# Reassigning the PSUM banks of the cross-attention output-projection tiles, with the matching waits on the tensor engine

A Trainium2 kernel in raw Bass, reviewed for correctness before it was run.

## The reference

~~~python
import numpy as np
import jax
import jax.numpy as jnp
def _softmax(x, axis=-1):
    return jax.nn.softmax(x, axis=axis)
def _gelu(x):
    return jax.nn.gelu(x, approximate=True)
def _silu(x):
    return jax.nn.silu(x)
def _sigmoid(x):
    return jax.nn.sigmoid(x)
def _layernorm(x, axis=-1, eps=1e-05):
    m = jnp.mean(x, axis=axis, keepdims=True)
    v = jnp.var(x, axis=axis, keepdims=True)
    return (x - m) / jnp.sqrt(v + eps)
def _scatter_add(tgt, idx, src, axis=0):
    return tgt.at[idx].add(src)
def _segment_sum(src, seg, n):
    return jax.ops.segment_sum(src, seg, n)
kernel_name = 'mk_decoder_preln_d1_seqx_r8_1fa57f'
def setup_inputs(seed: int=0):
    np.random.seed(seed)
    _w = jnp.asarray
    def _rec_inputs():
        import jax
        import jax.numpy as jnp
        _rk = jax.random.key(seed)
        x = 7.22e-05 + 1 * jax.random.normal(jax.random.fold_in(_rk, 1), (8, 128, 512), jnp.float32)
        _lenS = 128 - jax.random.randint(jax.random.fold_in(_rk, 7), (8,), 0, max(1, 128 // 4) + 1, jnp.int32)
        _lenS2 = 128 - jax.random.randint(jax.random.fold_in(_rk, 8), (8,), 0, max(1, 128 // 4) + 1, jnp.int32)
        _ctx_4096P = jax.random.normal(jax.random.fold_in(_rk, 11), (8, 16, 512), jnp.float32)
        _ctx_4096c = jax.random.dirichlet(jax.random.fold_in(_rk, 511), 0.3 * jnp.ones((16,), jnp.float32), (8, 128))
        _ctx_4096t = jnp.einsum('bsk,bkd->bsd', _ctx_4096c, _ctx_4096P)
        _ctx_4096t = _ctx_4096t * jax.lax.rsqrt(jnp.mean(jnp.square(_ctx_4096t)) + 1e-12) * 0.953939
        ctx_4096 = 4.13588e-05 + 0.999923 * (_ctx_4096t + 0.3 * jax.random.normal(jax.random.fold_in(_rk, 611), (8, 128, 512), jnp.float32))
        _validS = jnp.arange(128)[None, :] < _lenS[:, None]
        _validS2 = jnp.arange(128)[None, :] < _lenS2[:, None]
        _causal = jnp.tril(jnp.ones((128, 128), dtype=bool))
        mask_BxSxS2_bk0 = jnp.logical_not(jnp.broadcast_to(_validS2[:, None, :], (8, 128, 128)))
        return (x, ctx_4096, mask_BxSxS2_bk0)
    x, ctx_4096, mask_BxSxS2_bk0 = _rec_inputs()
    def _L0_attn_setup():
        import jax, jax.numpy as jnp
        import numpy as np
        import math
        DIM, NH, NKV, HD = (512, 32, 8, 128)
        BLOCK, NBLK, TOPK = (32, 128, 16)
        def apply_rope(x, cos, sin):
            b, l, h, d = x.shape
            xr = x.reshape(b, l, h, d // 2, 2)
            xe, xo = (xr[..., 0], xr[..., 1])
            c = cos[None, :, None, :]
            s = sin[None, :, None, :]
            oe = xe * c - xo * s
            oo = xe * s + xo * c
            return jnp.stack([oe, oo], axis=-1).reshape(b, l, h, d)
        key = jax.random.key(seed)
        ks = jax.random.split(key, 8)
        x = jax.random.normal(ks[0], (1, 1, DIM), dtype=jnp.float32)
        start_pos = 512
        inv_freq = 1.0 / 500000.0 ** (np.arange(0, HD, 2, dtype=np.float32) / HD)
        ang = np.float32(start_pos) * inv_freq
        freqs_cos = jnp.asarray(np.cos(ang))[None, :]
        freqs_sin = jnp.asarray(np.sin(ang))[None, :]
        sc = 0.02
        wq = jax.random.normal(ks[1], (NH * HD, DIM), dtype=jnp.float32) * sc
        wk = jax.random.normal(ks[2], (NKV * HD, DIM), dtype=jnp.float32) * sc
        wv = jax.random.normal(ks[3], (NKV * HD, DIM), dtype=jnp.float32) * sc
        wo = jax.random.normal(ks[4], (DIM, NH * HD), dtype=jnp.float32) * sc
        k_cache = jax.random.normal(ks[5], (NBLK, BLOCK, NKV, HD), dtype=jnp.float32)
        v_cache = jax.random.normal(ks[6], (NBLK, BLOCK, NKV, HD), dtype=jnp.float32)
        block_idx = jnp.sort(jax.random.randint(ks[7], (TOPK,), 0, NBLK, dtype=jnp.int32))
        return {'x': x, 'freqs_cos': freqs_cos, 'freqs_sin': freqs_sin, 'wq': wq, 'wk': wk, 'wv': wv, 'wo': wo, 'k_cache': k_cache, 'v_cache': v_cache, 'block_idx': block_idx}
    _L0_attn_all = _L0_attn_setup()
    _L0_attn_in = {k: v for k, v in _L0_attn_all.items() if k in ('freqs_cos', 'freqs_sin', 'wq', 'wk', 'wv', 'wo', 'k_cache', 'v_cache', 'block_idx')}
    del _L0_attn_all
    def _L0_xattn_setup():
        import jax, jax.numpy as jnp
        import numpy as np
        B, LQ, LK, D, H, DH = (2, 128, 128, 512, 32, 128)
        EPS = 1e-05
        def _rmsnorm(x, weight):
            var = jnp.mean(jnp.square(x), axis=-1, keepdims=True)
            return x * jax.lax.rsqrt(var + EPS) * weight
        key = jax.random.key(seed)
        ks = jax.random.split(key, 8)
        scale = 0.02
        return {'hidden_states': jax.random.normal(ks[0], (B, LQ, D), jnp.float32), 'key_value_states': jax.random.normal(ks[1], (B, LK, D), jnp.float32), 'attention_mask': jax.random.randint(ks[2], (B, LQ, LK), 0, 2) > 0, 'position_bias': jax.random.normal(ks[3], (H, LQ, LK), jnp.float32), 'ln_weight': jnp.ones((D,), jnp.float32), 'w_q': jax.random.normal(ks[4], (H * DH, D), jnp.float32) * scale, 'w_k': jax.random.normal(ks[5], (H * DH, D), jnp.float32) * scale, 'w_v': jax.random.normal(ks[6], (H * DH, D), jnp.float32) * scale, 'w_out': jax.random.normal(ks[7], (D, H * DH), jnp.float32) * scale}
    _L0_xattn_all = _L0_xattn_setup()
    _L0_xattn_in = {k: v for k, v in _L0_xattn_all.items() if k in ('position_bias', 'ln_weight', 'w_q', 'w_k', 'w_v', 'w_out')}
    del _L0_xattn_all
    def _L0_ffn_setup():
        import jax, jax.numpy as jnp
        import numpy as np
        D_MODEL = 512
        D_FF = 4 * D_MODEL
        B, S = (2, 256)
        key = jax.random.key(seed)
        kx, k1, kb1, k2, kb2 = jax.random.split(key, 5)
        s1 = 1.0 / np.sqrt(D_MODEL)
        s2 = 1.0 / np.sqrt(D_FF)
        return {'x': jax.random.normal(kx, (B, S, D_MODEL), dtype=jnp.float32), 'W1': jax.random.normal(k1, (D_MODEL, D_FF), dtype=jnp.float32) * s1, 'b1': jax.random.normal(kb1, (D_FF,), dtype=jnp.float32) * 0.01, 'W2': jax.random.normal(k2, (D_FF, D_MODEL), dtype=jnp.float32) * s2, 'b2': jax.random.normal(kb2, (D_MODEL,), dtype=jnp.float32) * 0.01}
    _L0_ffn_all = _L0_ffn_setup()
    _L0_ffn_in = {k: v for k, v in _L0_ffn_all.items() if k in ('W1', 'b1', 'W2', 'b2')}
    del _L0_ffn_all
    return {'x': x, 'ctx_4096': ctx_4096, 'mask_BxSxS2_bk0': mask_BxSxS2_bk0, 'L0_attn_freqs_cos': _L0_attn_in['freqs_cos'], 'L0_attn_freqs_sin': _L0_attn_in['freqs_sin'], 'L0_attn_wq': _L0_attn_in['wq'], 'L0_attn_wk': _L0_attn_in['wk'], 'L0_attn_wv': _L0_attn_in['wv'], 'L0_attn_wo': _L0_attn_in['wo'], 'L0_attn_k_cache': _L0_attn_in['k_cache'], 'L0_attn_v_cache': _L0_attn_in['v_cache'], 'L0_attn_block_idx': _L0_attn_in['block_idx'], 'L0_xattn_position_bias': _L0_xattn_in['position_bias'], 'L0_xattn_ln_weight': _L0_xattn_in['ln_weight'], 'L0_xattn_w_q': _L0_xattn_in['w_q'], 'L0_xattn_w_k': _L0_xattn_in['w_k'], 'L0_xattn_w_v': _L0_xattn_in['w_v'], 'L0_xattn_w_out': _L0_xattn_in['w_out'], 'L0_ffn_W1': _L0_ffn_in['W1'], 'L0_ffn_b1': _L0_ffn_in['b1'], 'L0_ffn_W2': _L0_ffn_in['W2'], 'L0_ffn_b2': _L0_ffn_in['b2']}
def reference(x, ctx_4096, mask_BxSxS2_bk0, L0_attn_freqs_cos, L0_attn_freqs_sin, L0_attn_wq, L0_attn_wk, L0_attn_wv, L0_attn_wo, L0_attn_k_cache, L0_attn_v_cache, L0_attn_block_idx, L0_xattn_position_bias, L0_xattn_ln_weight, L0_xattn_w_q, L0_xattn_w_k, L0_xattn_w_v, L0_xattn_w_out, L0_ffn_W1, L0_ffn_b1, L0_ffn_W2, L0_ffn_b2):
    import jax
    import jax.numpy as jnp
    def _L0_attn_ref(x, freqs_cos, freqs_sin, wq, wk, wv, wo, k_cache, v_cache, block_idx):
        import jax, jax.numpy as jnp
        import numpy as np
        import math
        DIM, NH, NKV, HD = (512, 32, 8, 128)
        BLOCK, NBLK, TOPK = (32, 128, 16)
        def apply_rope(x, cos, sin):
            b, l, h, d = x.shape
            xr = x.reshape(b, l, h, d // 2, 2)
            xe, xo = (xr[..., 0], xr[..., 1])
            c = cos[None, :, None, :]
            s = sin[None, :, None, :]
            oe = xe * c - xo * s
            oo = xe * s + xo * c
            return jnp.stack([oe, oo], axis=-1).reshape(b, l, h, d)
        b, l, _ = x.shape
        n_rep = NH // NKV
        q = (x @ wq.T).reshape(b, l, NH, HD)
        k = (x @ wk.T).reshape(b, l, NKV, HD)
        v = (x @ wv.T).reshape(b, l, NKV, HD)
        q = apply_rope(q, freqs_cos, freqs_sin)
        k = apply_rope(k, freqs_cos, freqs_sin)
        k_sel = k_cache[block_idx].reshape(-1, NKV, HD)
        v_sel = v_cache[block_idx].reshape(-1, NKV, HD)
        k_full = jnp.concatenate([k_sel, k[0]], axis=0)
        v_full = jnp.concatenate([v_sel, v[0]], axis=0)
        k_full = jnp.repeat(k_full.transpose(1, 0, 2)[None], n_rep, axis=1)
        v_full = jnp.repeat(v_full.transpose(1, 0, 2)[None], n_rep, axis=1)
        qh = q.transpose(0, 2, 1, 3)
        scores = jnp.einsum('bhld,bhtd->bhlt', qh, k_full) / math.sqrt(HD)
        attn = jax.nn.softmax(scores, axis=-1)
        out = jnp.einsum('bhlt,bhtd->bhld', attn, v_full)
        out = out.transpose(0, 2, 1, 3).reshape(b, l, NH * HD)
        return out @ wo.T
    def _L0_xattn_ref(hidden_states, key_value_states, attention_mask, position_bias, ln_weight, w_q, w_k, w_v, w_out):
        import jax, jax.numpy as jnp
        import numpy as np
        B, LQ, LK, D, H, DH = (2, 128, 128, 512, 32, 128)
        EPS = 1e-05
        def _rmsnorm(x, weight):
            var = jnp.mean(jnp.square(x), axis=-1, keepdims=True)
            return x * jax.lax.rsqrt(var + EPS) * weight
        x = _rmsnorm(hidden_states, ln_weight)
        b, lq, _ = x.shape
        lk = key_value_states.shape[1]
        h_q = (x @ w_q.T).reshape(b, lq, H, DH)
        h_k = (key_value_states @ w_k.T).reshape(b, lk, H, DH)
        h_v = (key_value_states @ w_v.T).reshape(b, lk, H, DH)
        score = jnp.einsum('bqhd,bkhd->bhqk', h_q, h_k)
        score = score + position_bias[None]
        m = attention_mask[:, None]
        score = jnp.where(m, score, -jnp.inf)
        score = jax.nn.softmax(score, axis=-1)
        score = jnp.where(m, score, 0.0)
        attn = jnp.einsum('bhqk,bkhd->bqhd', score, h_v).reshape(b, lq, H * DH)
        out = attn @ w_out.T
        return hidden_states + out
    def _L0_ffn_ref(x, W1, b1, W2, b2):
        import jax, jax.numpy as jnp
        import numpy as np
        D_MODEL = 512
        D_FF = 4 * D_MODEL
        B, S = (2, 256)
        orig_shape = x.shape
        flat_x = x.reshape(-1, D_MODEL)
        h = jax.nn.gelu(flat_x @ W1 + b1)
        y = h @ W2
        y = jnp.nan_to_num(y, nan=0.0, posinf=0.0, neginf=0.0)
        return y.reshape(orig_shape) + b2
    x = x + _L0_attn_ref(_layernorm(x, axis=-1), L0_attn_freqs_cos, L0_attn_freqs_sin, L0_attn_wq, L0_attn_wk, L0_attn_wv, L0_attn_wo, L0_attn_k_cache, L0_attn_v_cache, L0_attn_block_idx)
    x = x + _L0_xattn_ref(_layernorm(x, axis=-1), ctx_4096, mask_BxSxS2_bk0, L0_xattn_position_bias, L0_xattn_ln_weight, L0_xattn_w_q, L0_xattn_w_k, L0_xattn_w_v, L0_xattn_w_out)
    x = x + _L0_ffn_ref(_layernorm(x, axis=-1), L0_ffn_W1, L0_ffn_b1, L0_ffn_W2, L0_ffn_b2)
    return x
_drawn_inputs = setup_inputs
def setup_inputs(seed=0):
    import zlib
    import numpy as np
    out = dict(_drawn_inputs(seed))
    spreads = {'L0_xattn_ln_weight': (1.0, 0.6)}
    factors = {'L0_attn_freqs_cos': 2.672,
     'L0_attn_freqs_sin': 3.798,
     'L0_attn_wk': 8.0,
     'L0_attn_wv': 5.979,
     'L0_ffn_b1': 36.181,
     'L0_ffn_b2': 25.298,
     'L0_attn_k_cache': 8.0,
     'L0_attn_v_cache': 8.0}
    for name, (base, spread) in spreads.items():
        noise = np.random.default_rng([zlib.crc32(name.encode()), seed]).standard_normal(out[name].shape)
        drawn = base * np.exp(spread * noise) if base else spread * noise
        out[name] = jnp.asarray(drawn.astype(out[name].dtype))
    for name, factor in factors.items():
        out[name] = (out[name] * factor).astype(out[name].dtype)
    return out
~~~

## The kernel before

This version passed the check below.

Parts that the change does not touch are left out, as marked.

~~~python
from contextlib import ExitStack
import concourse.bass as bass
from concourse import mybir
F32 = mybir.dt.float32
F32R = mybir.dt.float32r
U8 = mybir.dt.uint8
I32 = mybir.dt.int32
ALU = mybir.AluOpType
ACT = mybir.ActivationFunctionType
AX_X = mybir.AxisListType.X
P = 128
B, D = 8, 512
C = D // P
TOK = B * P
HALF = TOK // 2
NH, NKV = 32, 8
REP = NH // NKV
TOPK, BLOCK, NBLK = 16, 32, 128
T = TOPK * BLOCK + P
KT = T // P
KB = T // BLOCK
TH = T // 2
FF = 4 * D
NF = FF // P
UNITS = 2 * NH
FUNITS = 2 * NF
SCALE = float(P) ** -0.5
EPS = 1e-5
NEG = -1e30
def decoder_layer(nc, x, ctxT, mask, fcos, fsin, wq, wk, wv, wo, kc, vc, bidx,
                  xbias, lnw, xwq, xwk, xwv, xwo, w1, b1, w2, b2, out):
    with ExitStack() as ctx:
        def sb(stack, name, shape, dt=F32):
            return stack.enter_context(nc.sbuf_tensor(name, shape, dt))
        def pair(stack, name, shape):
            return sb(stack, name + "_hi", shape, F32R), sb(stack, name + "_lo", shape, F32R)
        def sem(name):
            return ctx.enter_context(nc.semaphore(name))
# ... lines 39 to 103 left out
        with ExitStack() as ph:
            w1_raw = sb(ph, "w1_raw", [P, 2, C, P])
            w1_hi, w1_lo = pair(ph, "w1", [P, 2, C, P])
            w2_raw = sb(ph, "w2_raw", [P, 2, D])
            w2_hi, w2_lo = pair(ph, "w2", [P, 2, D])
            b1_sb = sb(ph, "b1_sb", [P, 2])
            b2_sb = sb(ph, "b2_sb", [P, D])
            hid = sb(ph, "hid", [P, 2, HALF])
            hid_hi, hid_lo = pair(ph, "hid", [P, 2, HALF])
            xn3 = sb(ph, "xn3", [P, B, D])
            yacc = sb(ph, "yacc", [P, B, D])
            finite = sb(ph, "finite", [P, B, D], I32)
            ysum = sb(ph, "ysum", [P, B, D])
        bank = ctx.enter_context(nc.psum_tensor("bank", [P, 8, 512], F32))
        s_x = [sem(f"x_in{b}") for b in range(B)]
        s_rope_in, s_idx_in = sem("rope_in"), sem("idx_in")
        s_kcache, s_vcache = sem("kcache_in"), sem("vcache_in")
        s_kvraw = [sem(f"kvraw_in{i}") for i in range(2)]
        s_ident = sem("ident_made")
        s_dve, s_pool = sem("dve_chain"), sem("pool_chain")
        L = {}
        for p in (1, 2, 3):
            for e in ("stat", "sqrt", "xn", "tr", "hi", "lo"):
                L[p, e] = sem(f"ln{p}_{e}")
        s_rope = sem("rope_made")
        s_kvhi, s_kvlo, s_kvmm, s_knew, s_ktr, s_kvev = (sem(n) for n in (
            "kv_hi_made", "kv_lo_made", "kv_product", "knew_roped", "knew_transposed", "kv_evacuated"))
        s_wqraw = [sem(f"wqraw_in{i}") for i in range(2)]
        s_woraw = [sem(f"woraw_in{i}") for i in range(2)]
        a_rot1, c_r1, c_s1 = sem("a_rot_products"), sem("c_reciprocal"), sem("c_score_hi")
        a = {n: sem("a_" + n) for n in (
            "Khi", "Klo", "Vhi", "Vlo", "rot", "wqhi", "wqlo", "wohi", "wolo", "S", "max", "exp", "tr",
            "pThi", "pTlo", "pv", "oThi", "oTlo", "q", "qhi", "qlo", "rinv", "wo", "y")}
        s_ctx, s_mask, s_lnw = [sem(f"ctx_in{i}") for i in range(2)], sem("mask_in"), sem("lnw_in")
        s_y0, s_xb = sem("yacc_cleared"), sem("residual_and_bias")
        s_chi, s_clo, s_neg, s_any = sem("ctx_hi_made"), sem("ctx_lo_made"), sem("negmask_made"), sem("anykey_made")
        s_xraw = {n: [sem(f"x{n}raw_in{i}") for i in range(2)] for n in ("q", "k", "o", "bias")}
        s_xvraw = sem("xvraw_in")
        c = {n: sem("c_" + n) for n in (
            "qwhi", "qwlo", "kwhi", "kwlo", "vwhi", "vwlo", "owhi", "owlo", "comb", "S", "score", "max", "exp",
            "tr", "pThi", "pTlo", "pv", "ohi", "osum", "oThi", "oTlo", "q", "qhi", "qlo", "k", "khi", "klo", "v", "vhi", "vlo",
            "rinv", "wo", "y", "res")}
        s_w1raw = [sem(f"w1raw_in{i}") for i in range(2)]
        s_w2raw = [sem(f"w2raw_in{i}") for i in range(2)]
        s_b = sem("b2_in")
        s_b1 = [sem(f"b1_in{i}") for i in range(2)]
        f = {n: sem("f_" + n) for n in (
            "w1hi", "w1lo", "w2hi", "w2lo", "h", "gelu", "hhi", "hlo", "y", "acc", "sum", "finite", "fin")}
        s_out = sem("out_written")
        S_bank = [bank[:, 2 * i:2 * i + 2, 0:TH] for i in range(2)]
        T_bank = [bank[:, 4 + i, :] for i in range(2)]
        O_bank, M_bank = bank[:, 6, :], bank[:, 7, :]
        XS_bank = bank[:, 0:2, :].rearrange("p b (t n) -> p (b t) n", t=2)
        XO_bank = bank[:, 2:4, :].rearrange("p b (t n) -> p (b t) n", t=2)
        XT_bank, XQ_bank, XK_bank, XV_bank = (bank[:, i, :] for i in (2, 4, 5, 6))
        XW_bank = [bank[:, i, :] for i in (7, 7, 1, 7)]
        H_bank = [bank[:, i, :] for i in range(2)]
        Y_bank = [bank[:, 2 + i, :] for i in range(4)]
        def ln_bank(p, b):
            return b if p == 3 else b % 4
        LAST1 = 4 * UNITS
        block = ctx.enter_context(nc.Block())
        @block.sync
        def _(sp):
            sp.dma_start(rope[:, 0, 0:64], fcos.partition_broadcast(P)).then_inc(s_rope_in, 16)
            sp.dma_start(rope[:, 1, 0:64], fsin.partition_broadcast(P)).then_inc(s_rope_in, 16)
            sp.dma_start(idx_sb[:, :], bidx).then_inc(s_idx_in, 16)
            for b in range(4):
                sp.dma_start(xacc[:, b, :], x[b]).then_inc(s_x[b], 16)
            for h in range(2):
                sp.dma_start(wq_raw[:, h], wq[h]).then_inc(s_wqraw[h], 16)
            kv_src = [wk[0], wk[1], wv[0], wv[1]]
            sp.dma_start(kv_raw[:, 0], kv_src[0]).then_inc(s_kvraw[0], 16)
            for b in range(4, B):
                sp.dma_start(xacc[:, b, :], x[b]).then_inc(s_x[b], 16)
            sp.dma_start(kv_raw[:, 1], kv_src[1]).then_inc(s_kvraw[1], 16)
            sp.wait_ge(s_idx_in, 16)
            for t in range(TOPK):
                blk = sp.value_load(idx_sb[0:1, t:t + 1], min_val=0, max_val=NBLK - 1)
                sp.dma_start(K_all[:, t], kc[bass.ds(blk, 1)].rearrange("a d g t -> (a d) g t"))\
                  .then_inc(s_kcache, 16)
                r = BLOCK * (t % (P // BLOCK))
                sp.dma_start(V_all[r:r + BLOCK, t // (P // BLOCK), :],
                             vc[bass.ds(blk, 1)].rearrange("a t n -> (a t) n")).then_inc(s_vcache, 16)
            for m in range(2, 4):
                sp.wait_ge(s_kvhi, m - 1)
                sp.wait_ge(s_kvlo, m - 1)
                sp.dma_start(kv_raw[:, m % 2], kv_src[m]).then_inc(s_kvraw[m % 2], 16)
            for h in range(2):
                sp.dma_start(wo_raw[:, h], wo[h]).then_inc(s_woraw[h], 16)
            sp.wait_ge(a["rot"], 1)
            sp.dma_start(wq_raw[:, 0], wq[2]).then_inc(s_wqraw[0], 16)
            def a_load(it, u):
                if u % 2:
                    return
                h, hp = it * 4 + u // 2, (u // 2) % 2
                if not isinstance(h, int) or h + 3 < NH:
                    sp.wait_ge(a["rot"], h + 2)
                    sp.dma_start(wq_raw[:, (hp + 1) % 2],
                                 wq[bass.ds(h + 3, 1)].rearrange("a p c n -> (a p) c n"))\
                      .then_inc(s_wqraw[(hp + 1) % 2], 16)
                if not isinstance(h, int) or h + 2 < NH:
                    sp.wait_ge(a["wohi"], h + 1)
                    sp.wait_ge(a["wolo"], h + 1)
                    sp.dma_start(wo_raw[:, hp], wo[bass.ds(h + 2, 1)].rearrange("a p n -> (a p) n"))\
                      .then_inc(s_woraw[hp], 16)
            a_load(0, 0)
            with sp.Fori(0, 7) as it:
                for u in range(1, 9):
                    a_load(it, u)
            for u in range(1, 8):
                a_load(7, u)
            for ch in range(C):
                if ch == 0:
                    sp.wait_ge(a["Vlo"], NH // 2)
                    sp.dma_start(xwv_raw[:, :, :], xwv[0]).then_inc(s_xvraw, 16)
                elif ch >= 2:
                    sp.wait_ge(s_clo, ch - 1)
                sp.dma_start(c_raw[:, ch % 2, :], ctxT[:, ch, :]).then_inc(s_ctx[ch % 2], 16)
# ... lines 223 to 237 left out
            def c_load(it, u):
# ... lines 239 to 242 left out
                if not static or h + 2 < NH:
                    for n, raw, src in (("q", xwq_raw, xwq), ("k", xwk_raw, xwk), ("o", xwo_raw, xwo)):
                        sp.wait_ge(c[n + "whi"], h + 1)
                        sp.wait_ge(c[n + "wlo"], h + 1)
                        src2 = src[bass.ds(h + 2, 1)]
                        src2 = src2.rearrange("a p c n -> (a p) c n") if n != "o" else src2.rearrange("a p n -> (a p) n")
                        sp.dma_start(raw[:, hp], src2).then_inc(s_xraw[n][hp], 16)
                    sp.wait_ge(c["comb"], 2 * h + 2)
# ... lines 251 to 262 left out
            for u in range(1, 8):
                c_load(14, u)
            sp.wait_ge(c["k"], UNITS)
            sp.dma_start(b2_sb[:, :], b2.partition_broadcast(P)).then_inc(s_b, 16)
            for h in range(2):
# ... lines 268 to 297 left out
        def _(pool):
# ... lines 299 to 321 left out
            def split_wq(h, hp, loads, first=False):
                rotate(None if first else h, hp, loads).then_inc(a_rot1, 1)
                pool.wait_ge(a_rot1, h + 1)
                g.tensor_tensor(wq_rot[:, :, :], wq_cos[:, :, :], wq_sin[:, :, :], ALU.add).then_inc(a["rot"], 1)
# ... lines 326 to 335 left out
            def a_step(it, u):
# ... lines 337 to 339 left out
                if u % 2 == 1 and (not isinstance(h, int) or h + 1 < NH):
                    split_lo(wo_lo[:, 1 - hp], wo_raw[:, 1 - hp], wo_hi[:, 1 - hp], a["wohi"], h + 1, a["wolo"])
                if isinstance(h, int) and UNITS - 6 <= it * 8 + u < UNITS - 2:
                    ch = it * 8 + u - (UNITS - 6)
                    split_lo(cT_lo[:, ch, :], c_raw[:, ch % 2, :], cT_hi[:, ch, :], s_chi, ch, s_clo)
            a_step(0, 0)
# ... lines 346 to 365 left out
            def c_step(it, u):
                n = it * 4 + u
                h, hp = it * 2 + u // 2, (u // 2) % 2
                static = isinstance(h, int)
                if not static or n + 2 < UNITS:
                    pool.wait_ge(c["score"], n + 1)
                    bias_mask(n + 2, u % 2, 1 - hp, (it + (u // 2 + 1) // 2 + 1) * 16)
                if u % 2 == 0 and (not static or h + 2 < NH):
# ... lines 374 to 407 left out
            for b in range(B):
                pool.wait_ge(f["acc"], 4 * FUNITS - (4 if b < 4 else 0) - 3 + b % 4)
                if b == 0:
                    pool.wait_ge(s_xb, B)
                g.tensor_tensor(ysum[:, b, :], yacc[:, b, :], xacc[:, b, :], ALU.add).then_inc(f["sum"], 1)
        @block.scalar
        def _(act):
# ... lines 415 to 417 left out
            def ln_sqrt(p, cnt):
                tiles = slice(4 * ((cnt - 1) // (2 if p == 2 else 1)), 4 * ((cnt - 1) // (2 if p == 2 else 1)) + 4)
                act.wait_ge(L[p, "stat"], cnt)
                s.activation(nrm[:, 1, tiles], nrm[:, 0, tiles], ACT.Sqrt).then_inc(L[p, "sqrt"], 1)
            def ln_hi(p, half):
                for b in range(4 * half, 4 * half + 4):
                    act.wait_ge(L[p, "tr"], b + 1)
                    copy(xT_hi[:, :, b * P:(b + 1) * P],
                         bank[:, ln_bank(p, b), :].rearrange("p (c n) -> p c n", c=C)).then_inc(L[p, "hi"], 1)
            def kv_split(m):
                act.wait_ge(s_kvraw[m % 2], 16 * (m // 2 + 1))
# ... lines 429 to 431 left out
            def kv_evac(m):
                if m < 2:
                    act.wait_ge(s_ktr, m + 1)
                    for g_ in range(4):
                        last = copy(K_all[:, TOPK:KB, 4 * m + g_, :],
                                    bank[:, 6, g_ * P:(g_ + 1) * P].rearrange("p (b t) -> p b t", t=BLOCK))
                else:
                    act.wait_ge(s_kvmm, m + 1)
                    last = copy(V_all[:, KT - 1, (m - 2) * D:(m - 1) * D], bank[:, 4 + m % 2, :])
                last.then_inc(s_kvev, 1)
            def wq_split(h, hp):
# ... lines 443 to 447 left out
            def kv_group(grp, slot):
# ... lines 449 to 451 left out
                copy(V_hi[:, slot], V_all[:, :, bass.ds(grp * P, P)] if not isinstance(grp, int)
                     else V_all[:, :, grp * P:(grp + 1) * P]).then_inc(a["Vhi"], 1)
            def exps(n, slot, i):
                act.wait_ge(a["max"], 4 * n + i + 1)
# ... lines 456 to 481 left out
            def a_step(it, u):
                n, k = it * 8 + u, u % 2
                h, hp = it * 4 + u // 2, (u // 2) % 2
                static = isinstance(n, int)
                more1, more2 = (not static or n + 1 < UNITS), (not static or n + 2 < UNITS)
                if not (static and n == 0):
                    act.wait_ge(a["pv"], n)
                    copy(oT_hi[:, :], O_bank).then_inc(a["oThi"], 1)
                for j in range(KT):
                    if j == 0:
                        if more1:
                            exps(n + 1, 1 - k, 0)
                        if more2:
                            act.wait_ge(a["q"], n + 3)
                            copy(q_hi[:, k], M_bank).then_inc(a["qhi"], 1)
                    if static and n == UNITS - 1 and j == 3:
                        raw_split(xwv_hi[:, :, :], xwv_raw[:, :, :], s_xvraw, 16, c["vwhi"])
                        for h_ in range(2):
                            raw_split(xwk_hi[:, h_], xwk_raw[:, h_], s_xraw["k"][h_], 16, c["kwhi"])
                            raw_split(xwq_hi[:, h_], xwq_raw[:, h_], s_xraw["q"][h_], 16, c["qwhi"])
                    act.wait_ge(a["tr"], KT * n + j + 1)
                    copy(pT_hi[:, j, :], T_bank[j % 2 if k == 0 else (j + 1) % 2]).then_inc(a["pThi"], 1)
                    if 0 < j < 4 and more1:
                        exps(n + 1, 1 - k, j)
                if k == 0 and (not static or h + 2 < NH):
                    wq_split(h + 2, hp)
                if k == 1 and (not static or h + 1 < NH):
                    raw_split(wo_hi[:, 1 - hp], wo_raw[:, 1 - hp], s_woraw[1 - hp],
                              (it * 2 + (u // 2 + 1) // 2 + 1) * 16, a["wohi"])
                if u % 4 == 1 and (not static or n // 4 + 1 < UNITS // 4):
                    kv_group(it + (u // 4 + 1) // 2, (u // 4 + 1) % 2)
                if static and UNITS - 6 <= n < UNITS - 2:
                    ch = n - (UNITS - 6)
                    act.wait_ge(s_ctx[ch % 2], 16 * (ch // 2 + 1))
                    copy(cT_hi[:, ch, :], c_raw[:, ch % 2, :]).then_inc(s_chi, 1)
# ... lines 517 to 520 left out
            for u in range(1, 8):
                a_step(7, u)
            act.wait_ge(a["pv"], UNITS)
            copy(oT_hi[:, :], O_bank).then_inc(a["oThi"], 1)
            def k_evac(n, k, cnt):
# ... lines 526 to 560 left out
            def c_step(it, u):
                n, k = it * 4 + u, u % 2
                h, hp = it * 2 + u // 2, (u // 2) % 2
                static = isinstance(n, int)
                more1, more2 = (not static or n + 1 < UNITS), (not static or n + 2 < UNITS)
                act.wait_ge(c["tr"], n + 1)
                copy(xpT[:, :, 0, :], XT_bank.rearrange("p (t n) -> p t n", t=4)).then_inc(c["pThi"], 1)
                vs = (u % 4 == 0 and not (static and n == 0)) or (u % 4 == 3 and more1)
                if vs:
                    vhalf = 1 if u % 4 == 0 else 0
                    cnt = (it + u // 4) * 4 + (2 if vhalf else 4)
                    v_evac(vhalf, 0, cnt + 1)
                if more1:
# ... lines 574 to 592 left out
                if u % 4 == 1 and (not static or it + u // 4 + 1 < NH // 2):
                    raw_split(xwv_hi[:, :, :], xwv_raw[:, :, :], s_xvraw, (it + u // 4 + 2) * 16, c["vwhi"])
                if static and n == UNITS - 2:
                    for h_ in range(2):
                        raw_split(w1_hi[:, h_], w1_raw[:, h_], s_w1raw[h_], 16, f["w1hi"])
# ... lines 598 to 635 left out
        def _(dve):
# ... lines 637 to 653 left out
            def layernorm(p, xn, half):
                sl = slice(4 * half, 4 * half + 4)
                cnt = (2 if p == 2 else 1) * half
                for b in range(4 * half, 4 * half + 4):
                    last = v.bn_aggr(meanvar[:, b, :], stats[:, b, :])
# ... lines 659 to 661 left out
                if p == 2:
# ... lines 663 to 669 left out
                    link(v.tensor_tensor(nrm[:, 6, sl], nrm[:, 5, sl], nrm[:, 7, sl], ALU.mult))
                factor = 6 if p == 2 else 5
                for b in range(4 * half, 4 * half + 4):
                    last = v.tensor_scalar(xn[:, b, :], xacc[:, b, :], meanvar[:, b, 0:1],
# ... lines 674 to 678 left out
            def ln_lo(p, half):
                for b in range(4 * half, 4 * half + 4):
                    dve.wait_ge(L[p, "hi"], b + 1)
                    v.tensor_tensor(xT_lo[:, :, b * P:(b + 1) * P],
                                    bank[:, ln_bank(p, b), :].rearrange("p (c n) -> p c n", c=C),
                                    xT_hi[:, :, b * P:(b + 1) * P], ALU.subtract).then_inc(L[p, "lo"], 1)
            dve.wait_ge(s_rope_in, 32)
# ... lines 686 to 698 left out
            def k_rope(m):
                dve.wait_ge(s_kvmm, m + 1)
                src = bank[:, 4 + m % 2, :].rearrange("p (g e n) -> p g e n", g=4, e=2)
                t_cos = knew[:, 0, :].rearrange("p (g e n) -> p g e n", g=4, e=2)
                t_sin = knew[:, 1, :].rearrange("p (g e n) -> p g e n", g=4, e=2)
# ... lines 704 to 712 left out
            def q_lo_evac(k, cnt):
                dve.wait_ge(a["qhi"], cnt)
                v.tensor_tensor(q_lo[:, k], M_bank, q_hi[:, k], ALU.subtract).then_inc(a["qlo"], 1)
            ln_lo(1, 0)
            kv_split(0)
# ... lines 718 to 724 left out
            def kv_group(grp, slot, cnt):
# ... lines 726 to 730 left out
                v.tensor_tensor(V_lo[:, slot], V_all[:, :, bass.ds(grp * P, P)] if not isinstance(grp, int)
                                else V_all[:, :, grp * P:(grp + 1) * P],
                                V_hi[:, slot], ALU.subtract).then_inc(a["Vlo"], 1)
            def maxes(n, slot, i):
# ... lines 735 to 747 left out
            def a_step(it, u):
                n, k = it * 8 + u, u % 2
                static = isinstance(n, int)
                more1, more2 = (not static or n + 1 < UNITS), (not static or n + 2 < UNITS)
                first = static and n == 0
                for j in range(KT):
                    if j < 4 and more1:
                        maxes(n + 1, 1 - k, j)
                    if j == 0:
# ... lines 757 to 760 left out
                        if more2:
                            dve.wait_ge(a["qhi"], n + 3)
                            v.tensor_tensor(q_lo[:, k], M_bank, q_hi[:, k], ALU.subtract).then_inc(a["qlo"], 1)
                    elif not first:
                        if j == 1:
                            dve.wait_ge(a["rinv"], n)
                        accumulate(a, n - 1, 1 - k, 1 - k, j - 1, M_bank, None)
                    dve.wait_ge(a["pThi"], KT * n + j + 1)
                    v.tensor_tensor(pT_lo[:, j, :], T_bank[j % 2 if k == 0 else (j + 1) % 2], pT_hi[:, j, :],
                                    ALU.subtract).then_inc(a["pTlo"], 1)
                if u % 4 == 1 and (not static or n // 4 + 1 < UNITS // 4):
                    kv_group(it + (u // 4 + 1) // 2, (u // 4 + 1) % 2, it * 2 + u // 4 + 2)
            a_step(0, 0)
# ... lines 774 to 776 left out
            for u in range(1, 8):
                a_step(7, u)
            out_lo(UNITS)
            dve.wait_ge(a["rinv"], UNITS)
            dve.wait_ge(a["y"], LAST1 - 4)
            ln_stats(0)
            for i in range(4):
                accumulate(a, UNITS - 1, 1, 1, i, bank[:, i, :], None)
            def v_evac(half, j, cnt):
                dve.wait_ge(c["vhi"], cnt)
                v.tensor_tensor(xV_lo[:, half, 2 * j:2 * j + 2, :], XV_bank.rearrange("p (t n) -> p t n", t=2),
                                xV_hi[:, half, 2 * j:2 * j + 2, :], ALU.subtract).then_inc(c["vlo"], 1)
            def xq_lo_evac(k, cnt):
                dve.wait_ge(c["qhi"], cnt)
                v.tensor_tensor(xq_lo[:, k], XQ_bank, xq_hi[:, k], ALU.subtract).then_inc(c["qlo"], 1)
            def xk_lo_evac(k, cnt):
                dve.wait_ge(c["khi"], cnt)
# ... lines 794 to 812 left out
            def c_score(n, slot, half):
# ... lines 814 to 817 left out
                v.tensor_tensor(xscore[:, slot], XS_bank[:, :, P:2 * P], xscore[:, slot], ALU.add)\
                 .then_inc(c["score"], 1)
                dve.wait_ge(c["score"], n + 1)
                v.tensor_reduce(negmax[:, slot, :], xscore[:, slot], AX_X, ALU.max, negate=True)\
                 .then_inc(c["max"], 1)
            c_score(0, 0, 0)
            def c_step(it, u):
                n, k = it * 4 + u, u % 2
                static = isinstance(n, int)
                more1, more2 = (not static or n + 1 < UNITS), (not static or n + 2 < UNITS)
                first = static and n == 0
                def acc(i):
                    if not first:
                        accumulate(c, n - 1, 1 - k, 1 - k, i, XW_bank[i], None)
                dve.wait_ge(c["pThi"], n + 1)
                v.tensor_tensor(xpT[:, :, 1, :], XT_bank.rearrange("p (t n) -> p t n", t=4), xpT[:, :, 0, :],
# ... lines 834 to 837 left out
                if vs:
                    vhalf = 1 if u % 4 == 0 else 0
                    cnt = (it + u // 4) * 4 + (2 if vhalf else 4)
                    v_evac(vhalf, 0, cnt + 1)
                if not first:
# ... lines 843 to 848 left out
                if more2:
                    dve.wait_ge(c["qhi"], n + 3)
                    v.tensor_tensor(xq_lo[:, k], XQ_bank, xq_hi[:, k], ALU.subtract).then_inc(c["qlo"], 1)
                dve.wait_ge(c_r1, n + 1)
                v.tensor_tensor(rinv[:, k, :], rinv[:, k, :], anykey[:, 4 * k:4 * k + 4], ALU.mult)\
# ... lines 854 to 873 left out
            for u in range(1, 8):
                c_step(14, u)
            dve.wait_ge(c["rinv"], UNITS)
            dve.wait_ge(c["y"], LAST1 - 4)
            ln_stats(0)
            for i in range(4):
                accumulate(c, UNITS - 1, 1, 1, i, bank[:, 4 + i, :], None)
            layernorm(3, xn3, 0)
            dve.wait_ge(c["y"], LAST1)
# ... lines 883 to 907 left out
            for b in range(B):
                if b % 4 == 0:
                    dve.wait_ge(f["acc"], 4 * FUNITS - (4 if b < 4 else 0))
                v.tensor_scalar(finite[:, b, :], yacc[:, b, :], 0.0, 0.0, ALU.mult, ALU.is_equal)\
                 .then_inc(f["finite"], 1)
# ... lines 913 to 917 left out
        def _(pe):
# ... lines 919 to 929 left out
            def ln_transpose(p, xn, half):
                for b in range(4 * half, 4 * half + 4):
# ... lines 932 to 934 left out
                    for ch in range(C):
                        last = t.transpose(bank[:, ln_bank(p, b), ch * P:(ch + 1) * P], xn[:, b, ch * P:(ch + 1) * P],
                                           ident[:, :])
                    last.then_inc(L[p, "tr"], 1)
            pe.wait_ge(s_ident, 1)
            def k_transpose(m):
# ... lines 941 to 943 left out
                for g_ in range(4):
                    last = t.transpose(bank[:, 6, g_ * P:(g_ + 1) * P], knew[:, 2, g_ * P:(g_ + 1) * P], ident[:, :])
                last.then_inc(s_ktr, 1)
            def queries(m, h, hp, half):
# ... lines 948 to 950 left out
            for half in range(2):
                ln_transpose(1, xn1, half)
                pe.wait_ge(L[1, "lo"], 4 * half + 4)
                if half:
                    pe.wait_ge(a["qlo"], 1)
                queries(half, 0, 0, half)
            for m in range(4):
# ... lines 958 to 960 left out
                for ch in range(C):
                    last = mm3(bank[:, 4 + m % 2, :], [z[:, ch, 0:P] for z in xT],
                               [z[:, ch, :] for z in kv_stage[m % 2]], ch == 0, ch == C - 1)
                last.then_inc(s_kvmm, 1)
                if m >= 1 and m <= 2:
                    k_transpose(m - 1)
            def scores(n, k, ks, i):
                cols = slice(i * P, (i + 1) * P)
                K = (K_hi, K_lo)
# ... lines 970 to 983 left out
            def a_step(it, u):
                n, k = it * 8 + u, u % 2
                h = it * 4 + u // 2
                static = isinstance(n, int)
                more1, more2 = (not static or n + 1 < UNITS), (not static or n + 2 < UNITS)
                first = static and n == 0
                ks = (u // 4) % 2
                for j in range(KT):
                    if j < 4 and more1:
                        if j == 0:
                            pe.wait_ge(a["qlo"], n + 2)
                            if u % 4 == 3:
                                pe.wait_ge(a["Klo"], it * 2 + u // 4 + 2)
                        pe.wait_ge(a["exp"], 4 * n + 4 + j - 1)
                        scores(n + 1, 1 - k, ((u + 1) // 4) % 2, j)
                    if j == 0:
                        if not first:
                            pv(n - 1, 1 - k, ((u - 1) // 4) % 2, KT - 1, it, u - 1)
                        if more2:
                            if first:
                                pe.wait_ge(a["qlo"], 2)
                            elif not static or n > 1:
                                pe.wait_ge(a["y"], 4 * n - 4)
                            queries(n + 2, h + 1, ((u + 2) // 2) % 2, k)
# ... lines 1008 to 1011 left out
                    for i in range(4):
                        last = t.transpose(T_bank[j % 2 if k == 0 else (j + 1) % 2][:, i * P:(i + 1) * P],
                                           prob[:, k, i, j * P:(j + 1) * P], ident[:, :])
                    last.then_inc(a["tr"], 1)
                    if j and not first:
                        if j == 1:
                            pe.wait_ge(a["oTlo"], n)
                            pe.wait_ge(a["qlo"], min(n + 3, UNITS) if static else n + 3)
                            if k == 1:
                                pe.wait_ge(a["wolo"], h + 1)
                        else:
                            pe.wait_ge(a["y"], 4 * n - 4 + j - 1)
                        a_out(n - 1, ((u - 1) // 2) % 2, j - 1, M_bank)
# ... lines 1025 to 1042 left out
            for u in range(1, 8):
                a_step(7, u)
            pv(UNITS - 1, 1, 1, KT - 1, 7, 7)
            pe.wait_ge(a["oTlo"], UNITS)
            for i in range(4):
                a_out(UNITS - 1, 1, i, bank[:, i, :])
            cT = (cT_hi, cT_lo)
            def values(half, j, cnt):
                if not isinstance(cnt, int) or cnt > 0:
                    pe.wait_ge(c["vlo"], cnt)
                for tt in range(2):
                    tok = (4 * half + 2 * j + tt) * P
                    for ch in range(C):
                        last = mm3(XV_bank[:, tt * 2 * P:(tt + 1) * 2 * P], [z[:, ch, tok:tok + P] for z in cT],
                                   [z[:, ch, :] for z in (xwv_hi, xwv_lo)], ch == 0, ch == C - 1)
                last.then_inc(c["v"], 1)
            def c_queries(h, hp, half):
                pe.wait_ge(c["qwlo"], h + 1)
                project(XQ_bank, [z[:, hp] for z in (xwq_hi, xwq_lo)], xT,
                        slice(half * HALF, (half + 1) * HALF)).then_inc(c["q"], 1)
            def c_keys(h, hp, half):
                pe.wait_ge(c["kwlo"], h + 1)
                project(XK_bank, [z[:, hp] for z in (xwk_hi, xwk_lo)], cT,
                        slice(half * HALF, (half + 1) * HALF)).then_inc(c["k"], 1)
            def c_scores(n, k):
                pe.wait_ge(c["qlo"], n + 1)
                pe.wait_ge(c["klo"], n + 1)
                for i in range(4):
                    cols = slice(i * P, (i + 1) * P)
                    t.matmul(XS_bank[:, i, :], xq_hi[:, k, cols], xk[:, k, i], start=True, stop=False)
                    last = t.matmul(XS_bank[:, i, :], xq_lo[:, k, cols], xk[:, k, i], start=False, stop=True)
                last.then_inc(c["S"], 1)
            pe.wait_ge(s_clo, C)
            pe.wait_ge(c["vwlo"], 1)
            values(0, 0, 0)
            values(0, 1, 1)
            c_keys(0, 0, 0)
            ln_transpose(2, xn2, 0)
            pe.wait_ge(L[2, "lo"], 4)
            c_queries(0, 0, 0)
            values(1, 0, 2)
            pe.wait_ge(c["klo"], 1)
            c_keys(0, 0, 1)
            ln_transpose(2, xn2, 1)
            values(1, 1, 3)
            pe.wait_ge(L[2, "lo"], B)
            pe.wait_ge(c["qlo"], 1)
            c_queries(0, 0, 1)
            c_scores(0, 0)
            def c_out(k, hp, i, M):
                last = mm3(M, [z[:, k, i * P:(i + 1) * P] for z in (xoT_hi, xoT_lo)],
                           [z[:, hp, :] for z in (xwo_hi, xwo_lo)], True, True)
                last.then_inc(c["wo"], 1)
            def c_step(it, u):
                n, k = it * 4 + u, u % 2
                h, hp = it * 2 + u // 2, (u // 2) % 2
                static = isinstance(n, int)
                more1, more2 = (not static or n + 1 < UNITS), (not static or n + 2 < UNITS)
                first = static and n == 0
                def o(i):
                    if not first:
                        if i == 0:
                            pe.wait_ge(c["oTlo"], n)
                            if k == 1:
                                pe.wait_ge(c["owlo"], h + 1)
                        if i == 2:
                            pe.wait_ge(c["score"], min(n + 2, UNITS) if static else n + 2)
                        elif i == 3:
                            pe.wait_ge(c["y"], 4 * n - 2)
                        elif not static or 4 * n - 4 + i > 0:
                            pe.wait_ge(c["y"], 4 * n - 4 + i)
                        c_out(1 - k, ((u - 1) // 2) % 2, i, XW_bank[i])
                pe.wait_ge(c["exp"], 4 * n + 4)
                if not first:
                    pe.wait_ge(c["osum"], n)
                for i in range(4):
                    last = t.transpose(XT_bank[:, i * P:(i + 1) * P], xprob[:, k, i, :], ident[:, :])
                last.then_inc(c["tr"], 1)
                if more1:
                    pe.wait_ge(c["score"], n + 1)
                    if not static or n > 1:
                        pe.wait_ge(c["y"], 4 * n - 5)
                    c_scores(n + 1, 1 - k)
                vs = (u % 4 == 0 and not first) or (u % 4 == 3 and more1)
                if vs:
                    vhalf = 1 if u % 4 == 0 else 0
                    cnt = (it + u // 4) * 4 + (2 if vhalf else 4)
                    if not vhalf:
                        pe.wait_ge(c["vwlo"], it + u // 4 + 2)
                    values(vhalf, 0, cnt)
                o(0)
                if more2:
                    pe.wait_ge(c["qlo"], n + 2)
                    c_queries(h + 1, 1 - hp, k)
                if vs:
                    values(vhalf, 1, cnt + 1)
                o(1)
                pe.wait_ge(c["pTlo"], n + 1)
                if u % 4 < 2:
                    pe.wait_ge(c["vlo"], (it + u // 4) * 4 + (2 if u % 4 == 0 else 4))
                for i in range(4):
                    t.matmul(XO_bank[:, i, :], xV_hi[:, k, i, hp * P:(hp + 1) * P], xpT[:, i], start=True, stop=False)
                    last = t.matmul(XO_bank[:, i, :], xV_lo[:, k, i, hp * P:(hp + 1) * P], xpT[:, i],
                                    start=False, stop=True)
                last.then_inc(c["pv"], 1)
                if more2:
                    pe.wait_ge(c["klo"], n + 2)
                    c_keys(h + 1, 1 - hp, k)
                o(2)
                o(3)
            for u in range(5):
                c_step(0, u)
            with pe.Fori(1, 14) as it:
                for u in range(1, 5):
                    c_step(it, u)
            for u in range(1, 8):
                c_step(14, u)
            pe.wait_ge(c["oTlo"], UNITS)
            pe.wait_ge(c["y"], LAST1 - 4)
            for i in range(4):
                c_out(1, 1, i, bank[:, 4 + i, :])
            ln_transpose(3, xn3, 0)
            pe.wait_ge(L[3, "lo"], 4)
            def hidden(n, h, hp, k):
                pe.wait_ge(f["w1lo"], h + 1)
                project(H_bank[k], [z[:, hp] for z in (w1_hi, w1_lo)], xT,
                        slice(k * HALF, (k + 1) * HALF)).then_inc(f["h"], 1)
            hidden(0, 0, 0, 0)
            ln_transpose(3, xn3, 1)
            pe.wait_ge(L[3, "lo"], B)
            def f_step(it, u):
                n, k = it * 4 + u, u % 2
                h, hp = it * 2 + u // 2, (u // 2) % 2
                static = isinstance(n, int)
                if not static or n + 1 < FUNITS:
                    if not static or n:
                        pe.wait_ge(f["hhi"], n)
                    hidden(n + 1, h + k, hp if k == 0 else 1 - hp, 1 - k)
                pe.wait_ge(f["hlo"], n + 1)
                if k == 0:
                    pe.wait_ge(f["w2lo"], h + 1)
                for i in range(4):
                    if not static or n:
                        pe.wait_ge(f["acc"], 4 * n - 4 + i + 1)
                    mm3(Y_bank[i], [z[:, k, i * P:(i + 1) * P] for z in (hid_hi, hid_lo)],
                        [z[:, hp, :] for z in (w2_hi, w2_lo)], True, True).then_inc(f["y"], 1)
            f_step(0, 0)
            with pe.Fori(0, 6) as it:
                for u in range(1, 5):
# ... lines 1192 to 1227 left out
def kernel(**inputs):
# ... lines 1229 to 1233 left out
    for name, a in layouts({k: np.asarray(v) for k, v in inputs.items()}).items():
        a = np.ascontiguousarray(a)
        arrays[f"in_{name}"] = a
        args.append(nc.dram_tensor(f"in_{name}", a.shape, mybir.dt.from_np(a.dtype), kind="ExternalInput").ap())
    out = nc.dram_tensor("out_x", (B, P, D), F32, kind="ExternalOutput").ap()
# ... lines 1239 to 1242 left out
~~~

## The change

The four output-projection tiles of each cross-attention unit used banks 7, 7, 1, 7, so the third tile shared a bank with the scores. The change places them in banks 7, 7, 7, 4: three take turns in bank 7 and the fourth borrows the query bank after the queries of that step have been evacuated. The score matmuls then no longer wait for output accumulation. The tensor engine's waits on `c["y"]` and `c["qlo"]` are rewritten to guard the new sharing.

~~~diff
--- before.py
+++ after.py
@@ -155,9 +155,9 @@
         O_bank, M_bank = bank[:, 6, :], bank[:, 7, :]
         XS_bank = bank[:, 0:2, :].rearrange("p b (t n) -> p (b t) n", t=2)
         XO_bank = bank[:, 2:4, :].rearrange("p b (t n) -> p (b t) n", t=2)
         XT_bank, XQ_bank, XK_bank, XV_bank = (bank[:, i, :] for i in (2, 4, 5, 6))
-        XW_bank = [bank[:, i, :] for i in (7, 7, 1, 7)]
+        XW_bank = [bank[:, i, :] for i in (7, 7, 7, 4)]
         H_bank = [bank[:, i, :] for i in range(2)]
         Y_bank = [bank[:, 2 + i, :] for i in range(4)]
         def ln_bank(p, b):
             return b if p == 3 else b % 4
@@ -1104,14 +1104,12 @@
                         if i == 0:
                             pe.wait_ge(c["oTlo"], n)
                             if k == 1:
                                 pe.wait_ge(c["owlo"], h + 1)
-                        if i == 2:
-                            pe.wait_ge(c["score"], min(n + 2, UNITS) if static else n + 2)
-                        elif i == 3:
-                            pe.wait_ge(c["y"], 4 * n - 2)
-                        elif not static or 4 * n - 4 + i > 0:
-                            pe.wait_ge(c["y"], 4 * n - 4 + i)
+                        if i == 3:
+                            pe.wait_ge(c["qlo"], min(n + 3, UNITS) if static else n + 3)
+                        elif i or not static or n > 1:
+                            pe.wait_ge(c["y"], 4 * n - 4 + i if i else 4 * n - 5)
                         c_out(1 - k, ((u - 1) // 2) % 2, i, XW_bank[i])
                 pe.wait_ge(c["exp"], 4 * n + 4)
                 if not first:
                     pe.wait_ge(c["osum"], n)
@@ -1119,10 +1117,8 @@
                     last = t.transpose(XT_bank[:, i * P:(i + 1) * P], xprob[:, k, i, :], ident[:, :])
                 last.then_inc(c["tr"], 1)
                 if more1:
                     pe.wait_ge(c["score"], n + 1)
-                    if not static or n > 1:
-                        pe.wait_ge(c["y"], 4 * n - 5)
                     c_scores(n + 1, 1 - k)
                 vs = (u % 4 == 0 and not first) or (u % 4 == 3 and more1)
                 if vs:
                     vhalf = 1 if u % 4 == 0 else 0
@@ -1132,8 +1128,10 @@
                     values(vhalf, 0, cnt)
                 o(0)
                 if more2:
                     pe.wait_ge(c["qlo"], n + 2)
+                    if not static or n > 1:
+                        pe.wait_ge(c["y"], 4 * n - 4)
                     c_queries(h + 1, 1 - hp, k)
                 if vs:
                     values(vhalf, 1, cnt + 1)
                 o(1)
~~~

## The check

The check is the build for the chip, then a run in the instruction-level simulator with its race detector on. The run must end, and the outputs must be finite and agree with the reference within bounds. The ways it can end:

A. it passes
B. a data race: two accesses to the same memory (SBUF, PSUM or DRAM) that nothing orders, a PSUM bank conflict among them
C. a semaphore race: a wait that different increments can meet, or an increment or clear that is not ordered with a wait and can change what the wait sees
D. deadlock or hang: instructions wait on each other for ever, whether the build finds the cycle, the simulator stops, or the run times out
E. NaN or inf turns up in an output or on the way
F. wrong values: finite, but they differ from the reference by more than the check allows
G. a read of memory that was never written or still holds another tile's data, or an access out of bounds
H. the build refuses the kernel: no space, an operand or instruction that the hardware rules do not allow, or a check of the builder such as low-precision accumulation
I. the chip stops the program with an error

## The review, before the run

**Counting.** `acc(i)` of unit m raises `c["y"]` to 4m+i+1. The old guards rely on the order 0, 1, 2, 3. In step n, `o(i)` handles unit n-1, whose tile i finishes at 4n-3+i. The `c["qlo"]` count for query m is m+1.

**Bank 7.**
- `o(0)` follows tile 2 of unit n-2, which finishes at 4(n-2)+3 = 4n-5. The wait is `4 * n - 5`.
- `o(1)` needs tile 0, at 4n-3. The wait is 4n-4+1.
- `o(2)` needs tile 1, at 4n-2. The wait is 4n-4+2.
- At n=1, `o(0)` has no wait. No earlier cross-attention tile exists, and the old code had none there either.

**Bank 4, shared with XQ.**
- PE writes query n+2, ACT copies it to `xq_hi`, and DVE subtracts after `c["qhi"]`. `o(3)` then waits for `c["qlo"]` n+3, which covers both readers.
- DVE reads tile 3 after `c["wo"]`. The next step's query waits for y ≥ 4(n+1)-4 = 4n, exactly tile 3 of unit n-1.
- In steps 0 and 1 the y wait is skipped. The first tile 3 is written at the end of step 1, and step 2 waits for y ≥ 4.
- In steps 62 and 63 no query is issued, so that y wait is absent. `o(2)` has already waited for 246 and 250, above the 244 and 248 needed, and `min(n + 3, UNITS)` caps qlo at 64.

**Banks 0 and 1.** They now hold only scores inside the loop, so dropping the y wait before `c_scores` is sound; `c["score"]` n+1 remains. The old `o(2)` also waited for score 64 at the end. `ln_transpose(3, xn3, 0)` reuses these banks, and step 63 waits for `c["exp"]` 256. ACT's exp should follow `c["max"]`, which follows DVE's wait on score 64. That closes it.

**Epilogue.** `c_out(1, 1, i, bank[:, 4 + i, :])` waits for y ≥ 252, which is all of unit 62, including tile 3 in bank 4 and tile 2 in bank 7.

**Deadlock.**
- The old `o(0)` already waited for 4n-4 just before the queries, so the moved wait adds no dependency.
- The old `o(3)` already waited for `acc(1)`. Moving that wait to `o(2)` could close a cycle only if DVE needed tile 2 before `acc(1)`, contrary to the accumulation order.
- The new edge is `o(3)` on qlo n+3. It would deadlock if DVE ran `acc(3)` before its query subtraction, or if ACT's query copy waited on this step's last projection. The subtraction is early in DVE's step, before `rinv`. `acc` is a helper with its own `first` guard, which suggests calls spread through the step. Those calls and ACT's query copy are in lines left out. The old code also waited for qlo n+3 soon after, in the next step's `c_scores`.

**Transitive orders.** PE's operand slots are guarded by `oTlo`, `owlo`, `qlo` and `klo`, all kept. ACT's weight splits follow `c["tr"]`, which in-order matmul completion still places after the previous step's projections. DVE's repeated updates of an `xacc` tile are two units apart, well inside the remaining y waits.

**Accumulation bits.** The Trainium skill's PSUM page says a first matmul clears the bits of the whole bank in the quadrants written. The query group in bank 4 is complete and evacuated before `mm3(..., True, True)` starts there, and the bank-7 groups are serial. A bank collision here needs two engines at once, which these waits exclude.

**Loop indices.** Dynamic n runs from 5 to 56. Every new expression is positive and affine, and qlo reaches at most 59 in the loop. Shapes, dtypes and numerics are unchanged, and DVE picks up the new bank through `XW_bank[i]`.

**Least trust.** The `o(3)` wait on `c["qlo"]`, because the DVE order it relies on is partly unseen.

A 83%, B 6%, C 1%, D 7%, E 0.5%, F 1%, G 0.5%, H 0.5%, I 0.5%.

Forecast: A.

## The result

The version passed the check.

## Which parts matter

Each of these was run through the same check:

- the change without its part at lines 1108 to 1113 (from `if i == 2:`) of the kernel before: failed with a data race ("PsumBankConflict: PSUM bank conflict (core 0): DVE READ(bank) and the earlier PE WRITE(bank) both use PSUM bank 7, partitions 0-31, and nothing orders them: the earlier instruction is PE instruction #5681 and engine DVE is only synchronized with PE instructions through #5658. Two engines may not access one 2048-byte PSUM bank within the same 32-partition quadrant at the same time, reads included and whether or not their bytes overlap (here partitions 0-127 on PE and 0-127 on DVE): the bank is one single-ported RAM per partition and the hardware does not ")
- the change without its part at lines 1123 to 1124 (from `if not static or n > 1:`) of the kernel before: passed the check
- the change without its part at lines 1136 to 1136 (from `c_queries(h + 1, 1 - hp, k)`) of the kernel before: failed with a data race ("PsumBankConflict: PSUM bank conflict (core 0): PE WRITE(bank) and the earlier DVE READ(bank) both use PSUM bank 4, partitions 0-31, and nothing orders them: the earlier instruction is DVE instruction #1228 and engine PE is only synchronized with DVE instructions through #1227. Two engines may not access one 2048-byte PSUM bank within the same 32-partition quadrant at the same time, reads included and whether or not their bytes overlap (here partitions 0-127 on DVE and 0-127 on PE): the bank is one single-ported RAM per partition and the hardware does not")

## Why

**Bank 7, three tiles in turn.** PE writes tiles 0, 1 and 2 of unit n-1 into bank 7, and DVE reads each in `accumulate(c, n - 1, 1 - k, 1 - k, i, XW_bank[i], None)`. PE must not write a tile there until DVE has read the one before. Tile i of unit m is done when `c["y"]` reaches 4m+i+1.
- `o(0)` waits for 4n-5, which is tile 2 of unit n-2.
- `o(1)` waits for 4n-3, which is tile 0 of unit n-1.
- `o(2)` waits for 4n-2, which is tile 1 of unit n-1.

The run without the part at lines 1108 to 1113 decides how much this matters. It kept the new bank list with the old waits in `o`, so `o(2)` waited on `c["score"]` and never for tile 1. It failed with a bank conflict on bank 7, a DVE read against an earlier PE write.

The message puts the PE write 23 instructions past the last one DVE was synchronized with. That fits tile 2's write overtaking the read of tile 1. Between them stand eight products into `XO_bank`, the key projection and tile 2's own products. The total is 23 if `project` issues twelve matmuls, `mm3` three, and waits are not numbered as instructions; both bodies are left out.

**Bank 4, tile 3 then queries.** DVE reads tile 3 of unit n-1 in step n and raises `c["y"]` to 4n. The next query projection, in step n+1, waits for 4(n+1)-4 = 4n through `pe.wait_ge(c["y"], 4 * n - 4)`. The condition `n > 1` is right, because the first tile 3 is written at the end of step 1 and step 2 waits for 4.

Without this wait the run failed on bank 4, a PE write against an earlier DVE read. PE was synchronized with DVE through #1227, and the read was #1228. That fits `o(0)` being satisfied by tile 2 (4n-5) while tile 3 was the next DVE instruction. The wait is one count higher than the one in `o(0)`, and that one count is what protects the bank.

**Bank 4, queries then tile 3.** In step n, PE writes query n+2, ACT copies it, and DVE subtracts after `dve.wait_ge(c["qhi"], n + 3)`, raising `c["qlo"]` to n+3. `o(3)` waits for exactly that count. With n+2 the wait would add nothing, since the same step has already waited for n+2 before `c_queries`. The `min(n + 3, UNITS)` keeps the last steps from waiting for a query that is never made.

**Scores.** Banks 0 and 1 lose their output tile, so `c_scores` no longer needs the wait on `c["y"]`. Keeping that wait passed, and so did the full change without it. The removal is permitted but not required for correctness.

**Loop exit.** The last output tiles go to banks 4 to 7 after `pe.wait_ge(c["y"], LAST1 - 4)`. That is 252, the last tile of unit 62, so banks 4 and 7 are both free of earlier output tiles; the last queries in bank 4 are covered by the `c["qlo"]` wait in `o(3)`.

**Not settled.** No run removes the `c["qlo"]` wait in `o(3)` by itself. The printed message of the first failing run names bank 7 only, so it says nothing about bank 4. The order of DVE's `acc` calls within a step is in lines left out; the pass shows no deadlock, but the printed text does not show why. Whether the new layout is faster is also not shown.

## On a chip

Nothing shown was run on a chip. The Trainium skill's PSUM page says the hardware neither arbitrates nor stalls on a bank collision but raises an error and may return wrong data, so the same semaphore counts have to hold under the chip's own timing. The code attaches its increments to the matmuls themselves, which that page asks for.

## The review in hindsight

The forecast was right. The deciding step was to give each tile its exact finishing count and match every new wait to the previous user of its bank: "`o(2)` needs tile 1, at 4n-2" and "The next step's query waits for y ≥ 4(n+1)-4 = 4n, exactly tile 3 of unit n-1". Those are the two places where the runs with a part left out fail, on bank 7 and on bank 4.

The review also held that "dropping the y wait before `c_scores` is sound", and the full version passing without that wait agrees with it. The run that kept the wait passed too.

Its deadlock argument for the new edge on `c["qlo"]` was hedged openly, and it put its doubt there. The pass answers that doubt about the order on DVE, but no run isolates the wait. The 6% given to a data race names the kind of fault these waits guard against: each of the two parts whose absence broke the kernel broke it as a bank conflict.

## What to carry to other kernels

When tiles move between PSUM banks, list for each bank the sequence of writers and readers and give each a semaphore count. Then check that the waits before every write cover every earlier reader of that bank, on each engine, since a wait one count too low can leave a reader unordered. A moved tile needs guards on both sides: the tile must wait for the old tenant's readers, and the old tenant must wait for the tile's reader. A wait that guarded the former bank is not needed for that tile any more; if it is left in place, check that it closes no cycle. The run that kept the one before `c_scores` passed, and what it costs in time is not shown.
